# A change to a kernel

A Trainium2 kernel in raw Bass. Each change is traced through the code before it is run; then its result is given, and at the end why.

## The inputs

From the reference program:

~~~python
kernel_name = 'mk_vit_tower_postln_d2_tok_img512_r4_1fc5e0'
~~~

The reference program's inputs, by name, type and shape:

~~~text
x: float32 [32, 3, 96, 96]
L0_tok_W_main: float32 [64, 768]
L0_tok_b_main: float32 [64]
L0_tok_W_sx: float32 [16, 768]
L0_tok_b_sx: float32 [16]
L0_tok_W_sy: float32 [16, 768]
L0_tok_b_sy: float32 [16]
L0_tok_ln_g: float32 [128]
L0_tok_ln_b: float32 [128]
L0_attn_ke_w1: float32 [128, 128]
L0_attn_ke_b1: float32 [128]
L0_attn_ke_w2: float32 [128, 64]
L0_attn_ke_b2: float32 [64]
L0_attn_qe_w1: float32 [128, 128]
L0_attn_qe_b1: float32 [128]
L0_attn_qe_w2: float32 [128, 64]
L0_attn_qe_b2: float32 [64]
L0_attn_amp_w: float32 [128, 64]
L0_attn_amp_b: float32 [64]
L0_attn_v_w: float32 [128, 128]
L0_attn_v_b: float32 [128]
L0_attn_ln_g: float32 [128]
L0_attn_ln_b: float32 [128]
L0_attn_out_w: float32 [128, 128]
L0_attn_out_b: float32 [128]
L0_ffn_gamma: float32 [128]
L0_ffn_beta: float32 [128]
L0_ffn_Wd: float32 [64, 128, 128]
L0_ffn_spline_bases: float32 [64, 128, 16]
L0_ffn_spline_slopes: float32 [64, 128, 16]
L0_ffn_Wu: float32 [64, 128, 128]
L0_ffn_scale: float32 [64]
L1_attn_W_qkvb: float32 [1544, 128]
L1_attn_W_o: float32 [128, 512]
L1_attn_ln_g: float32 [128]
L1_attn_ln_b: float32 [128]
L1_ffn_gate_w: float32 [8, 128]
L1_ffn_w1: float32 [8, 512, 128]
L1_ffn_w2: float32 [8, 128, 512]
L1_ffn_w3: float32 [8, 512, 128]
L1_ffn_sw1: float32 [512, 128]
L1_ffn_sw2: float32 [128, 512]
~~~

## The kernel

This version passes the check below. Parts that the changes do not touch are left out, as marked.

~~~python
from contextlib import ExitStack
import concourse.bass as bass
from concourse import mybir
from concourse.alu_op_type import AluOpType as ALU
F32 = mybir.dt.float32
BF16 = mybir.dt.bfloat16
I32 = mybir.dt.int32
U8 = mybir.dt.uint8
ACT = mybir.ActivationFunctionType
X = mybir.AxisListType.X
D = 128
NIMG, NPATCH = 32, 36
TI = 11
PI = 3 * NPATCH
# ... lines 15 to 24 stand in the diff
E0, E1 = 64, 8
GRID = 16
NH, HD = 8, 64
# ... lines 28 to 30 left out
TILES4 = [(0, 4), (4, 8), (8, 11)]
TILES9 = [(0, 4), (4, 8), (8, 9)]
# ... lines 33 to 35 left out
ROWS = ["tok_g", "tok_b", "v_b", "out_b", "l1_g", "l1_b"]
# ... lines 37 to 43 left out
CAT, NCONST = places()
def vit_kernel(nc, A, out, stop=99, dbg=None):
    with ExitStack() as ctx:
        def sb(name, shape, dt=F32):
            return ctx.enter_context(nc.sbuf_tensor(name, shape, dt))
        cst = sb("cst", [128, NCONST])
        C = {n: cst[:, a:b] for n, (a, b) in CAT.items()}
        rows = sb("rows", [128, len(ROWS) * 128])
        R = {n: rows[:, i * 128:(i + 1) * 128] for i, n in enumerate(ROWS)}
# ... lines 53 to 60 stand in the diff
        regW = sb("regW", [128, 2 * E0 * 128])
        wd, wu = regW[:, 0:E0 * 128], regW[:, E0 * 128:]
        W1 = E1 * INNER
# ... lines 64 to 70 stand in the diff
        B = [sb(f"B{i}", [128, NI if i < 4 else N + 128]) for i in range(6)]
        HA = sb("HA", [128, TI, 128])
        HB = sb("HB", [128, TI, 128])
        stats = sb("stats", [128, TI, 6])
        mv = sb("mv", [128, TI, 2])
        rstd = sb("rstd", [128, TI])
        mhalf = sb("mhalf", [128, TI])
# ... lines 78 to 92 left out
        pos = sb("pos", [128, NT])
# ... lines 94 to 123 left out
        beta = sb("beta", [128, NT, NH])
# ... lines 125 to 131 left out
        ps = ctx.enter_context(nc.psum_tensor("ps", [128, 4096], F32))
        def bank(b, n=512, p=128):
            return ps[0:p, b * 512:b * 512 + n]
        S = {}
# ... lines 136 to 144 stand in the diff
             "accs_copied", "hn_ready", "posrow_ready")
        sems("tab_split", "tab_high", "tab_low", "tab_ps", "tab_used", "mask_ready", "mask_used", "hs_ready", "h2_ready", "h2T_ready", "rows_used")
        sems("qk_ps", "v_ps", "relu_done", "vb_done", "prod_done", "ft_ps", "ft_done", "gram_ps", "nt_done", "gram_used", "beta_ps", "beta_done", "xT_ps", "xT_done",
             "n_ps", "n_done", "w_done", "n2_ps", "n2_done", "a_ps", "a_done", "n4_done", "x_ps", "x8_done", "e_ps", "m_ps", "m_done", "masks_done", "grams_copied", "e_done",
             "d_done", "t_ps", "o_ps", "o_done", "ot_ps", "ot_done", "y_ps", "y_done", "l1_step", "rv_done", "scales_done")
        sems("h3_ready", "h3T_ready", "gate_ps", "s1_ps", "s1_used", "sh_ps", "up_ps", "silu_done", "up_used", "g_done",
             "y1_ps", "y1_copied", "ov_up_ready", "ov_down_ready", "ffn_wd_used", "h3T_ps", "top_ready", "wtop_exp", "es_copied")
        block = ctx.enter_context(nc.Block())
        count = {}
# ... lines 154 to 163 left out
        def post(ins, name):
            ins.then_inc(S[name], 1)
            count[name] = count.get(name, 0) + 1
# ... lines 167 to 177 stand in the diff
                   nt_done=4, grams_copied=4, masks_done=4, n_ps=2, n_done=2, w_done=2, n2_ps=2, n2_done=2, a_ps=2, a_done=2,
# ... lines 179 to 185 left out
        SHARED = [(i, *cg) for i, cg in enumerate([(c, g) for c in range(4) for g in range(2)] + [(c, 2) for c in range(4)])]
        def shared_bank(n):
            return (5 if n < 8 else 6) + n % 2
        def wait_tile(eng, j):
            return lambda name, c: eng.wait_ge(S[name], j * PER[name] + c)
        @block.sync
        def _(sp):
# ... lines 193 to 201 stand in the diff
            load(scale_row[:], A["scale"].partition_broadcast(128), "in_const")
            load(attw[:], A["attw"], "in_att")
            load(wd, A["wd"], "in_wd")
            load(wu, A["wu"], "in_wu")
# ... lines 206 to 212 stand in the diff
                sp.wait_ge(S["win_ps"], 2 * (HG + LG))
                for dst, n in ((w1, "w1"), (sw1, "sw1"), (sw2, "sw2")):
                    load(dst, A[n], "in_ffn")
                sp.wait_ge(S["y_done"], NT - 1)
                sp.wait_ge(S["v_ps"], NT)
                sp.wait_ge(S["masks_done"], 4 * NT)
                load(w3, A["w3"], "in_ffn2")
                load(w2, A["w2"], "in_ffn2")
            if stop < 5:
# ... lines 222 to 231 stand in the diff
                sp.dma_start(dbg[:, 0:N], HA[:, 0:NT, :].rearrange("p a b -> p (a b)")).then_inc(S["stored"], 16)
            elif stop == 4:
                sp.wait_ge(S["h3_ready"], NT)
                sp.dma_start(dbg[:, 0:N], HB[:, 0:NT, :].rearrange("p a b -> p (a b)")).then_inc(S["stored"], 16)
            else:
                sp.wait_ge(S["y_final"], NT)
                sp.dma_start(out, HA[:, 0:NT, :]).then_inc(S["stored"], 16)
            sp.wait_ge(S["stored"], 16)
# ... lines 240 to 349 stand in the diff
                    for i in range(j + 1):
# ... lines 351 to 364 left out
                for j in range(NT):
# ... lines 366 to 375 left out
                    if j == 6:
                        pe.wait_ge(S["pair_cols"], r + 1)
                        for c in range(2):
# ... lines 379 to 395 stand in the diff
                    pe.wait_ge(S["unsort_used"], n - 2)
# ... lines 397 to 657 left out
                return
# ... lines 659 to 666 stand in the diff
            def up(k):
# ... lines 668 to 705 left out
                unsort(1, i)
# ... lines 707 to 780 stand in the diff
            def posrow(r, o):
                act.wait_ge(S["rows_ps"], r + 1)
                post(nc.scalar.activation(B[3][:, 0:N], ps[:, o:o + N], ACT.Copy), "posrow_ready")
# ... lines 784 to 799 left out
            act.wait_ge(S["pairs_ready"], 1)
            post(nc.scalar.activation(B[4][:, 0:N].rearrange("p (g n) -> p g n", g=3),
                                      ps[:, 1536:3072].rearrange("p (g n) -> p g n", g=3)[:, :, 0:384], ACT.Identity,
                                      scale=Cc["gamma"], bias=Cc["beta"]), "sorted_ready")
# ... lines 804 to 860 left out
            def shared_up(n):
                _, c, g = SHARED[n]
# ... lines 863 to 878 left out
            for j in range(NT):
# ... lines 880 to 896 left out
                for h in range(2):
                    w("e_ps", h + 1)
                    nc.scalar.activation(first[:, 4 * h:4 * h + 4, :], bank(E_BANK[h], 256).rearrange("p (h e) -> p h e", h=4),
                                         ACT.Copy).then_inc(S["e_done"], 1)
# ... lines 901 to 916 left out
                nc.scalar.activation(outT, bank(OT_BANK), ACT.Copy).then_inc(S["ot_done"], 1)
# ... lines 918 to 921 left out
# ... lines 922 to 931 stand in the diff
# ... lines 932 to 957 left out
        def _(pool):
# ... lines 959 to 978 stand in the diff
            post(nc.gpsimd.tensor_tensor(tab_lo, tab[0:E0, :], tab_lo, ALU.subtract), "tab_split")
            pool.wait_ge(S["in_wd"], 16)
            pool.wait_ge(S["in_wu"], 16)
            pool.wait_ge(S["pairs_ready"], 1)
# ... lines 983 to 1000 left out
            def gram_masks(j, q):
# ... lines 1002 to 1005 left out
                nc.gpsimd.tensor_tensor(smm[j % 2][:, two, :], grams[:, q % 2, :, 128:256],
                                        C["maskS"].unsqueeze(1).to_broadcast([128, 2, 128]), ALU.mult).then_inc(S["masks_done"], 1)
            for j in range(NT + 2):
# ... lines 1009 to 1018 left out
                if j < NT:
# ... lines 1020 to 1022 left out
                    nc.gpsimd.tensor_tensor(hb[:, j % 2, :], HA[:, j, :], R["l1_b"], ALU.add).then_inc(S["hb_ready"], 1)
            if stop > 4:
                unsort(3 * NT)
        @block.vector
# ... lines 1027 to 1079 stand in the diff
                step(nc.vector.tensor_scalar(tmp, src, 0.0, times, ALU.is_gt, ALU.mult))
                step(nc.vector.tensor_scalar(src, src, 0.0, times, ALU.is_lt, ALU.mult))
                step(nc.vector.tensor_tensor(dst, tmp, src, ALU.subtract))
            sign(tsig8[:], tsum[:], srow[:], 8.0)
# ... lines 1084 to 1132 stand in the diff
            step(nc.vector.tensor_reduce(kmax[:], key[:], X, ALU.max))
            step(nc.vector.tensor_tensor(oh[:, :, 0, :], key[:], kmax[:].unsqueeze(2).to_broadcast([128, NT, E0]), ALU.is_equal))
# ... lines 1135 to 1179 left out
                done(dve, nc.vector.tensor_copy(ovx[0:1, :], ps[0:1, 512:512 + NOV]), "pairs_ready")
# ... lines 1181 to 1235 left out
            for g in range(1, GRID):
                m = masks[:, g % 2, :]
                dve.wait_ge(S["mask_ready"], g)
                for c in range(3):
# ... lines 1240 to 1243 left out
                    src = ps[:, o:o + 1024].rearrange("p (v n) -> p v n", v=2)[:, :, 0:384]
                    dst = picked[:, :, c * 384:(c + 1) * 384]
# ... lines 1246 to 1260 left out
            def own(ins):
# ... lines 1262 to 1404 left out
def pack(a):
# ... lines 1406 to 1433 stand in the diff
            "l1_g": a["L1_attn_ln_g"], "l1_b": a["L1_attn_ln_b"]}
    o["rows"] = np.concatenate([rows[n] for n in ROWS])
# ... lines 1436 to 1481 left out
def kernel(**inputs):
# ... lines 1483 to 1487 left out
    A = {k: nc.dram_tensor(f"in_{k}", v.shape, F32, kind="ExternalInput").ap() for k, v in packed.items()}
# ... lines 1489 to 1492 left out
~~~

## The check

Each version is built for the chip and then run in the instruction-level simulator with its race detector on. The run must end, and the outputs must be finite and agree with the reference within bounds. A version can fail by a data race, a semaphore race, a deadlock, NaN or inf, wrong values, a read of memory that it has not written, or a refusal by the build. The simulator fills memory that was never written with NaN and refuses most reads of bytes that still belong to an earlier tile. The race detector takes semaphore waits and drains, with what follows from them, as order. Queue order serves between TensorE's matmuls and transposes, except in the row-tile case below; on another engine it does not order a compute instruction's write after an earlier compute instruction's read, whatever the distance. It also counts as data races, when nothing orders them, two engines on one PSUM bank and 32-partition quadrant, reads included; two matmuls from different row tiles of one tiling mode into one bank and quadrant; and two Pool instructions in which different Q7 cores both read or both write the same 16 partitions, the cores being counted from each operand's start partition. A wait on an engine's compute instruction covers its earlier compute instructions. Most reads of SBUF or PSUM bytes last written under another tensor's name are refused, padding included.

## Change 1, to the kernel above

~~~diff
--- before.py
+++ after.py
@@ -15,10 +15,7 @@
 NI = TI * PI
 NT = 9
 N = NT * 128
-IMG = 12 * 12
-KF = 96
-NBLK = (NIMG + 1) * IMG
-CH = 396
+KC = 6
 EPS = 1e-5
 PI32 = 3.1415927410125732
 BELOW1 = 0.99999994
@@ -53,8 +50,8 @@
         scale_row = sb("scale_row", [128, E0])
         cols = sb("cols", [128, len(COLS)])
         Cc = {n: cols[:, i:i + 1] for i, n in enumerate(COLS)}
-        regA = sb("regA", [128, 2 * NBLK])
-        blocks = regA[0:KF, :].rearrange("p (k n) -> p k n", k=2)
+        regA = sb("regA", [128, 9504])
+        patches = regA[:, 0:KC * NI].rearrange("p (k n) -> p k n", k=KC)
         tab = regA[:, 0:4096]
         tab_hi = regA[:, 4096:6144].bitcast(BF16)
         tab_lo = regA[0:E0, 6144:8192].bitcast(BF16)
@@ -64,7 +61,7 @@
         w1, w3, w2 = regW[:, 0:W1], regW[:, W1:2 * W1], regW[:, 2 * W1:3 * W1]
         sw1, sw2 = regW[:, 3 * W1:3 * W1 + INNER], regW[:, 3 * W1 + INNER:3 * W1 + 2 * INNER]
         gate = sb("gate", [128, E1])
-        tokw = sb("tokw", [KF, 8 * 256])
+        tokw = sb("tokw", [128, KC * 256])
         attw = sb("attw", [128, 7 * 128])
         qkvw = sb("qkvw", [128, 3 * 512 + 8])
         wo = sb("wo", [128, 4 * 128])
@@ -136,9 +133,9 @@
         def sems(*names):
             for n in names:
                 S[n] = ctx.enter_context(nc.semaphore(n))
-        sems("in_const", "in_tok", "in_blocks0", "in_blocks1", "in_blocks2", "in_wd", "in_wu", "in_att", "in_tab", "in_qkv", "in_ffn", "in_ffn2", "stored")
+        sems("in_const", "in_tok", "in_patches0", "in_patches1", "in_patches2", "in_wd", "in_wu", "in_att", "in_tab", "in_qkv", "in_ffn", "in_ffn2", "stored")
         sems("dve_step", "act_step", "pool_step", "consts_made", "pads_zero", "var_ready", "rstd_ready")
-        sems("tok_ps", "tok_own", "tok_used", "h0_ready", "job_ps", "job_used", "z0_ready", "phase_held", "kq_ready", "score_ready",
+        sems("tok_ps", "tok_own", "tok_used", "h0_ready", "job_ps", "job_act", "job_dve", "z_abs", "ln_ready", "phase_abs", "phase_held", "sines", "kq_ready",
              "retr_ready", "h1_ready", "h1b_ready", "z1_ready", "dve_h1b", "tab_rest", "y_final", "sgT_ready", "sig_ready", "key_ps", "key_used")
         sems("oh_ready", "rank_ps", "cnt_ready", "start_ps", "route_cols", "rows_ps", "pair_cols", "late_ps", "slots_ready", "pairs_ps", "pairs_ready",
              "perm_made", "perm_used", "unperm_made", "unsort_ps", "unsort_used", "tile_var", "tile_rstd", "hb_ready", "twice_ready", "sorted_ps", "sorted_ready", "win_ps", "upper_ps", "win_copied", "upper_copied", "upper_ready", "merged", "u_ready", "cell_ready", "first_cells", "cells_free", "ov0_ready", "yT_ps",
@@ -167,11 +164,21 @@
         def done(eng, ins, name):
             post(ins, name)
             eng.wait_ge(S[name], count[name])
-        J = {}
-        jn = 0
-        for what in ["tokT", "h0T", "w1k", "w1q", "amp", "w2k", "w2q", "v", "score", "retr", "rnT", "att", "h1T", "h1B", "z1T"]:
-            J[what] = jn
-            jn += 3
+        JOBS = [("tokT", 0, "act"), ("tokT", 1, "act"), ("h0T", 0, "act"), ("w1k", 0, "act"), ("w1q", 0, "act"), ("tokT", 2, "act"),
+                ("amp", 0, "dve"), ("v", 0, "dve"), ("h0T", 1, "act"), ("w1k", 1, "act"), ("w1q", 1, "act"), ("amp", 1, "dve"),
+                ("v", 1, "dve"), ("h0T", 2, "act"), ("w1k", 2, "act"), ("w1q", 2, "act"), ("amp", 2, "dve"), ("v", 2, "dve")]
+        JOBS += [("w2k", g, "act") for g in range(3)] + [("w2q", g, "act") for g in range(3)]
+        JOBS += [("score", 0, "dve"), ("retr", 0, "dve"), ("score", 1, "dve"), ("retr", 1, "dve"), ("rnT", 0, "act"), ("att", 0, "dve"),
+                 ("score", 2, "dve"), ("retr", 2, "dve"), ("rnT", 1, "act"), ("att", 1, "dve"), ("rnT", 2, "act"), ("att", 2, "dve")]
+        JOBS += [(what, g, "act") for what in ("h1T", "h1B", "z1T") for g in range(3)]
+        JOB = {(what, g): n for n, (what, g, _) in enumerate(JOBS)}
+        def wait_used(eng, n):
+            mine = JOBS[n][2]
+            eng.wait_ge(S["job_" + mine], sum(j[2] == mine for j in JOBS[:n + 1]))
+        def wait_full(eng, what, g):
+            n = JOB[what, g]
+            eng.wait_ge(S["job_ps"], n + 1)
+            return job_bank(n)
         def job_bank(n):
             return ((n + 6) % 8) * 512
         PER = dict(qk_ps=1, v_ps=1, relu_done=1, vb_done=1, prod_done=1, ft_ps=8, ft_done=8, gram_ps=4,
@@ -193,9 +200,8 @@
             def load(dst, src, name):
                 sp.dma_start(dst, src).then_inc(S[name], 16)
             load(tokw[:], A["tokw"], "in_tok")
-            for c in range(3):
-                a, b = 11 * IMG * c, 11 * IMG * (c + 1)
-                load(blocks[:, :, a:b], A["blocks"][:, :, a:b], f"in_blocks{c}")
+            for g, (a, b) in enumerate(TILES4):
+                load(patches[:, :, a * PI:b * PI], A["patches"][:, :, a * PI:b * PI], f"in_patches{g}")
             load(rows[:], A["rows"].partition_broadcast(128), "in_const")
             load(cst[:], A["consts"], "in_const")
             load(cols[:], A["cols"], "in_const")
@@ -206,7 +212,7 @@
             load(qkvw[:], A["qkvw"], "in_qkv")
             load(wo[:], A["wo"], "in_qkv")
             load(gate[:], A["gate"], "in_qkv")
-            sp.wait_ge(S["tok_ps"], 3)
+            sp.wait_ge(S["tok_ps"], 6)
             load(tab[0:E0, :], A["tab"], "in_tab")
             load(tab[E0:128, :], A["tab"], "in_tab")
             if stop > 3:
@@ -222,10 +228,10 @@
                 for n, v in (("in_wd", 16), ("in_wu", 16), ("in_att", 16), ("in_tab", 32), ("in_qkv", 48)):
                     sp.wait_ge(S[n], v)
             if stop == 1:
-                sp.wait_ge(S["h0_ready"], 1)
+                sp.wait_ge(S["h0_ready"], 3)
                 sp.dma_start(dbg[0:PI, :], HA[0:PI, :, :].rearrange("p a b -> p (a b)")).then_inc(S["stored"], 16)
             elif stop == 2:
-                sp.wait_ge(S["h1b_ready"], 3)
+                wait_used(sp, JOB["h1B", 2])
                 sp.dma_start(dbg[:, 0:N], HB[:, 0:NT, :].rearrange("p a b -> p (a b)")).then_inc(S["stored"], 16)
             elif stop == 3:
                 sp.wait_ge(S["h2_ready"], NT)
@@ -240,110 +246,134 @@
         @block.tensor
         def _(pe):
             I = C["ident"]
-            pe.wait_ge(S["in_tok"], 16)
-            for c in range(3):
-                pe.wait_ge(S[f"in_blocks{c}"], 16)
-                n = 0
-                for y in range(2):
-                    for x in range(2):
-                        for k in range(2):
-                            v = blocks[:, k, c * 11 * IMG:(c + 1) * 11 * IMG]
-                            v = v.rearrange("p (m y j x) -> p y x m j", y=2, x=2, j=6)[:, y, x]
-                            for i in range(2):
-                                o = (2 * c + i) * 512
-                                last = nc.tensor.matmul(ps[:, o:o + CH], tokw[:, n * 256 + i * 128:n * 256 + i * 128 + 128], v,
-                                                        start=(n == 0), stop=(n == 7))
-                            n += 1
+            def tokenize(g, far):
+                a, b = TILES4[g]
+                w = (b - a) * PI
+                for k in range(KC):
+                    last = nc.tensor.matmul(ps[:, (2 * g + far) * 512:(2 * g + far) * 512 + w],
+                                            tokw[:, k * 256 + far * 128:k * 256 + far * 128 + 128],
+                                            patches[:, k, a * PI:b * PI], start=(k == 0), stop=(k == KC - 1))
                 post(last, "tok_ps")
-            def job(n):
+            def job(what, g):
+                n = JOB[what, g]
+                assert n == count.get("job_ps", 0)
                 if n >= 8:
-                    pe.wait_ge(S["job_used"], n - 7)
+                    wait_used(pe, n - 8)
+                elif n >= 6:
+                    pe.wait_ge(S["tok_used"], 3)
+                elif n >= 2:
+                    pe.wait_ge(S["tok_used"], 2)
                 return job_bank(n)
-            def tiles_T(what, src, p, groups, w):
-                for g, (a, b) in enumerate(groups):
-                    o = job(J[what] + g)
-                    for t in range(a, b):
-                        last = nc.tensor.transpose(ps[:, o + (t - a) * w:o + (t - a) * w + w], src[0:p, t, :], I[0:p, 0:p])
-                    post(last, "job_ps")
-            def columns(what, w, src, ready):
-                for g in range(3):
-                    o = job(J[what] + g)
-                    pe.wait_ge(S["job_used"], ready + g + 1)
-                    post(nc.tensor.matmul(ps[:, o:o + CH], w, src[:, g * CH:(g + 1) * CH], start=True, stop=True), "job_ps")
+            def tiles_T(what, g, src, p, groups, w):
+                a, b = groups[g]
+                o = job(what, g)
+                for t in range(a, b):
+                    last = nc.tensor.transpose(ps[:, o + (t - a) * w:o + (t - a) * w + w], src[0:p, t, :], I[0:p, 0:p])
+                post(last, "job_ps")
+            def columns(what, g, w, src):
+                a, b = TILES4[g]
+                o = job(what, g)
+                post(nc.tensor.matmul(ps[:, o:o + (b - a) * PI], w, src[:, a * PI:b * PI], start=True, stop=True), "job_ps")
+            def rows_of(what, g, left, right):
+                a, b = TILES4[g]
+                o = job(what, g)
+                for t in range(a, b):
+                    r = right(t)
+                    w = r.shape[-1]
+                    last = nc.tensor.matmul(ps[0:PI, o + (t - a) * w:o + (t - a + 1) * w], left(t), r, start=True, stop=True)
+                post(last, "job_ps")
+            def tile_of(buf, p=128):
+                return lambda t: buf[0:p, t * PI:(t + 1) * PI]
             def att_w(i):
                 return attw[:, i * 128:(i + 1) * 128]
-            pe.wait_ge(S["in_const"], 64)
-            pe.wait_ge(S["tok_used"], 3)
-            for g, (a, b) in enumerate(TILES4):
-                o = job(J["tokT"] + g)
+            def tokens_back(g):
+                pe.wait_ge(S["tok_used"], g + 1)
+                if g == 0:
+                    pe.wait_ge(S["in_const"], 64)
+                a, b = TILES4[g]
+                o = job("tokT", g)
                 for t in range(a, b):
                     last = nc.tensor.transpose(ps[0:PI, o + (t - a) * 128:o + (t - a) * 128 + 128],
                                                B[1][:, t * PI:(t + 1) * PI], I)
                 post(last, "job_ps")
+            def first_layers(g):
+                pe.wait_ge(S["h0_ready"], g + 1)
+                if g == 0:
+                    pe.wait_ge(S["in_att"], 16)
+                tiles_T("h0T", g, HA, PI, TILES4, PI)
+                wait_used(pe, JOB["h0T", g])
+                columns("w1k", g, att_w(0), B[0])
+                columns("w1q", g, att_w(1), B[0])
+            def amplitudes_values(g):
+                columns("amp", g, att_w(4), B[0])
+                rows_of("v", g, tile_of(B[0]), lambda t: att_w(5))
+            pe.wait_ge(S["in_tok"], 16)
+            for g in range(3):
+                pe.wait_ge(S[f"in_patches{g}"], 16)
+                tokenize(g, 0)
+                if g:
+                    tokens_back(g - 1)
+                tokenize(g, 1)
             if stop == 1:
+                tokens_back(2)
                 return
-            pe.wait_ge(S["h0_ready"], 1)
-            tiles_T("h0T", HA, PI, TILES4, PI)
-            pe.wait_ge(S["in_att"], 16)
-            columns("w1k", att_w(0), B[0], J["h0T"])
-            columns("w1q", att_w(1), B[0], J["h0T"])
-            columns("amp", att_w(4), B[0], J["h0T"])
-            columns("w2k", att_w(2), B[1], J["w1k"])
-            columns("w2q", att_w(3), B[2], J["w1q"])
-            for g, (a, b) in enumerate(TILES4):
-                o = job(J["v"] + g)
-                for t in range(a, b):
-                    last = nc.tensor.matmul(ps[0:PI, o + (t - a) * 128:o + (t - a) * 128 + 128],
-                                            B[0][:, t * PI:(t + 1) * PI], att_w(5), start=True, stop=True)
-                post(last, "job_ps")
-            pe.wait_ge(S["kq_ready"], 2)
-            for g, (a, b) in enumerate(TILES4):
-                o = job(J["score"] + g)
-                for t in range(a, b):
-                    last = nc.tensor.matmul(ps[0:PI, o + (t - a) * PI:o + (t - a) * PI + PI],
-                                            B[3][:, t * PI:(t + 1) * PI], B[4][:, t * PI:(t + 1) * PI],
-                                            start=True, stop=True)
-                post(last, "job_ps")
-            for g, (a, b) in enumerate(TILES4):
-                o = job(J["retr"] + g)
-                pe.wait_ge(S["score_ready"], g + 1)
-                if g == 0:
-                    pe.wait_ge(S["z0_ready"], 1)
-                for t in range(a, b):
-                    last = nc.tensor.matmul(ps[0:PI, o + (t - a) * 128:o + (t - a) * 128 + 128],
-                                            B[5][0:PI, t * PI:(t + 1) * PI], HB[0:PI, t, :], start=True, stop=True)
-                post(last, "job_ps")
-            pe.wait_ge(S["retr_ready"], 1)
-            tiles_T("rnT", HB, PI, TILES4, PI)
-            for g, (a, b) in enumerate(TILES4):
-                o = job(J["att"] + g)
-                if g == 0:
-                    pe.wait_ge(S["job_used"], J["rnT"] + 3)
-                for t in range(a, b):
-                    last = nc.tensor.matmul(ps[0:PI, o + (t - a) * 128:o + (t - a) * 128 + 128],
-                                            B[1][:, t * PI:(t + 1) * PI], att_w(6), start=True, stop=True)
-                post(last, "job_ps")
-            pe.wait_ge(S["h1_ready"], 1)
-            tiles_T("h1T", HA, PI, TILES4, PI)
-            for g, (a, b) in enumerate(TILES9):
-                o = job(J["h1B"] + g)
-                if g == 0:
-                    pe.wait_ge(S["job_used"], J["h1T"] + 3)
-                for t in range(a, b):
-                    last = nc.tensor.transpose(ps[:, o + (t - a) * 128:o + (t - a) * 128 + 128],
-                                               B[0][:, t * 128:(t + 1) * 128], I)
-                post(last, "job_ps")
+            first_layers(0)
+            tokens_back(2)
+            amplitudes_values(0)
+            first_layers(1)
+            amplitudes_values(1)
+            first_layers(2)
+            amplitudes_values(2)
+            for g in range(3):
+                wait_used(pe, JOB["w1k", g])
+                columns("w2k", g, att_w(2), B[1])
+            for g in range(3):
+                wait_used(pe, JOB["w1q", g])
+                columns("w2q", g, att_w(3), B[2])
+            def score(g):
+                pe.wait_ge(S["kq_ready"], g + 1)
+                rows_of("score", g, tile_of(B[3]), tile_of(B[4]))
+            def retrieve(g):
+                wait_used(pe, JOB["score", g])
+                wait_used(pe, JOB["v", g])
+                rows_of("retr", g, tile_of(B[5], PI), lambda t: HB[0:PI, t, :])
+            def out_layer(g):
+                pe.wait_ge(S["retr_ready"], g + 1)
+                tiles_T("rnT", g, HB, PI, TILES4, PI)
+                wait_used(pe, JOB["rnT", g])
+                rows_of("att", g, tile_of(B[1]), lambda t: att_w(6))
+            score(0)
+            retrieve(0)
+            score(1)
+            retrieve(1)
+            out_layer(0)
+            score(2)
+            retrieve(2)
+            out_layer(1)
+            out_layer(2)
+            for g in range(3):
+                pe.wait_ge(S["h1_ready"], g + 1)
+                tiles_T("h1T", g, HA, PI, TILES4, PI)
+            wait_used(pe, JOB["h1T", 2])
+            for g in range(3):
+                tiles_T("h1B", g, B[0][:, 0:N].rearrange("p (t n) -> p t n", n=128), 128, TILES9, 128)
             if stop == 2:
                 return
             pe.wait_ge(S["z1_ready"], 1)
-            tiles_T("z1T", HA, 128, TILES9, 128)
+            for g in range(3):
+                tiles_T("z1T", g, HA, 128, TILES9, 128)
             pe.wait_ge(S["sig_ready"], 1)
-            pe.wait_ge(S["job_used"], J["z1T"] + 3)
+            wait_used(pe, JOB["z1T", 2])
             for t in range(NT):
                 for i, w in enumerate((tsig8, csigb)):
                     last = nc.tensor.matmul(ps[:, t * E0:(t + 1) * E0], sgT[:, t * 128:(t + 1) * 128], w[:],
                                             start=(i == 0), stop=(i == 1))
             post(last, "key_ps")
+            def position_rows(o):
+                for j in range(NT):
+                    last = nc.tensor.matmul(ps[:, o + j * 128:o + (j + 1) * 128], pos[:, j:j + 1].to_broadcast([128, 128]),
+                                            I, start=True, stop=True)
+                post(last, "rows_ps")
             def route_and_sort(E, r, dup, src, meanwhile=lambda n: None):
                 pe.wait_ge(S["oh_ready"], r + 1)
                 for j in range(NT):
@@ -379,17 +409,15 @@
                             last = nc.tensor.matmul(ps[0:1, 512 + c * 128:512 + c * 128 + NOV], small[0:NOV, 9 + c:10 + c],
                                                     I[0:NOV, 0:NOV], start=True, stop=True)
                         post(last, "pairs_ps")
+                    if j == NT - 1 and r == 1:
+                        pe.wait_ge(S["pairs_ready"], 2)
+                        position_rows(0)
                     n = r * NT + j
                     pe.wait_ge(S["perm_made"], n + 1)
                     for g in range(3):
                         last = nc.tensor.matmul(ps[:, 1536 + g * 512:1536 + g * 512 + 384], src[:, j, :],
                                                 B[1 + j % 2][:, g * 384:(g + 1) * 384], start=(j == 0), stop=(j == NT - 1))
                     post(last, "perm_used")
-            def position_rows(o):
-                for j in range(NT):
-                    last = nc.tensor.matmul(ps[:, o + j * 128:o + (j + 1) * 128], pos[:, j:j + 1].to_broadcast([128, 128]),
-                                            I, start=True, stop=True)
-                post(last, "rows_ps")
             def unsort(r, i):
                 n = r * NT + i
                 if i >= 3:
@@ -659,8 +687,6 @@
             ffn_tokens_T(1)
             gate_logits(1)
             route_and_sort(E1, 1, 1, HB, shared_up)
-            pe.wait_ge(S["pairs_ready"], 2)
-            position_rows(0)
             pe.wait_ge(S["in_ffn2"], 32)
             pe.wait_ge(S["sorted_ready"], 2)
             pe.wait_ge(S["posrow_ready"], 2)
@@ -707,74 +733,72 @@
         @block.scalar
         def _(act):
             act.wait_ge(S["in_const"], 64)
-            for c in range(3):
-                act.wait_ge(S["tok_ps"], c + 1)
-                post(nc.scalar.activation(B[1][:, c * CH:(c + 1) * CH], ps[:, 2 * c * 512:2 * c * 512 + CH], ACT.Identity,
+            def own_channels(g):
+                a, b = TILES4[g]
+                act.wait_ge(S["tok_ps"], 2 * g + 2)
+                post(nc.scalar.activation(B[1][:, a * PI:b * PI], ps[:, 2 * g * 512:2 * g * 512 + (b - a) * PI], ACT.Identity,
                                           bias=Cc["tok_bias"]), "tok_own")
-            def consume(n):
-                act.wait_ge(S["job_ps"], n + 1)
-                return job_bank(n)
-            def columns(what, dst, func, **kw):
-                for g in range(3):
-                    o = consume(J[what] + g)
-                    post(nc.scalar.activation(dst[:, g * CH:(g + 1) * CH], ps[:, o:o + CH], func, **kw), "job_used")
-            for g, (a, b) in enumerate(TILES4):
-                o = consume(J["tokT"] + g)
+            def tokens_back(g):
+                a, b = TILES4[g]
+                o = wait_full(act, "tokT", g)
                 v = ps[0:PI, o:o + (b - a) * 128].rearrange("p (t q r e) -> p r t q e", q=4, r=2, e=16)
                 nc.scalar.activation(HA[0:PI, a:b, 0:64].rearrange("p t (q e) -> p t q e", e=16), v[:, 1], ACT.Copy)
-                post(nc.scalar.activation(HA[0:PI, a:b, 64:128].rearrange("p t (q e) -> p t q e", e=16), v[:, 0], ACT.Copy), "job_used")
+                post(nc.scalar.activation(HA[0:PI, a:b, 64:128].rearrange("p t (q e) -> p t q e", e=16), v[:, 0], ACT.Copy), "job_act")
+            def columns(what, g, dst, func, **kw):
+                a, b = TILES4[g]
+                o = wait_full(act, what, g)
+                post(nc.scalar.activation(dst[:, a * PI:b * PI], ps[:, o:o + (b - a) * PI], func, **kw), "job_act")
+            def first_layers(g):
+                columns("h0T", g, B[0], ACT.Copy)
+                columns("w1k", g, B[1], ACT.Gelu, bias=Cc["ke_b1"])
+                columns("w1q", g, B[2], ACT.Gelu, bias=Cc["qe_b1"])
+            own_channels(0)
+            own_channels(1)
+            tokens_back(0)
+            own_channels(2)
+            tokens_back(1)
             if stop == 1:
+                tokens_back(2)
                 return
-            for g, (a, b) in enumerate(TILES4):
-                o = consume(J["h0T"] + g)
-                post(nc.scalar.activation(B[0][:, a * PI:b * PI], ps[:, o:o + (b - a) * PI], ACT.Copy), "job_used")
-            columns("w1k", B[1], ACT.Gelu, bias=Cc["ke_b1"])
-            columns("w1q", B[2], ACT.Gelu, bias=Cc["qe_b1"])
-            columns("amp", B[5], ACT.Identity, bias=Cc["amp_b"])
-            columns("w2k", B[3], ACT.Tanh, bias=Cc["ke_b2"])
-            columns("w2q", B[4], ACT.Tanh, bias=Cc["qe_b2"])
-            for g, (a, b) in enumerate(TILES4):
-                o = consume(J["v"] + g)
-                post(nc.scalar.activation(HB[0:PI, a:b, :], ps[0:PI, o:o + (b - a) * 128].rearrange("p (t d) -> p t d", d=128),
-                                          ACT.Copy), "job_used")
-            act.wait_ge(S["job_used"], J["v"] + 3)
+            first_layers(0)
+            tokens_back(2)
+            first_layers(1)
+            first_layers(2)
+            wait_used(act, JOB["amp", 2])
+            done(act, nc.scalar.activation(B[0][:], B[5][:, 0:NI], ACT.Abs), "z_abs")
+            done(act, nc.scalar.activation(B[0][:], B[0][:], ACT.Exp, scale=-1.0), "z_abs")
+            post(nc.scalar.activation(B[0][:], B[0][:], ACT.Ln, bias=C["one"]), "ln_ready")
+            for what, dst, bias in (("w2k", B[3], "ke_b2"), ("w2q", B[4], "qe_b2")):
+                for g in range(3):
+                    columns(what, g, dst, ACT.Tanh, bias=Cc[bias])
+            wait_used(act, JOB["w2q", 2])
             for i in range(2):
-                done(act, nc.scalar.activation(B[3 + i][0:64, 0:NI], B[3 + i][0:64, 0:NI], ACT.Abs), "act_step")
-                act.wait_ge(S["phase_held"], i + 1)
-                done(act, nc.scalar.activation(B[3 + i][:, 0:NI], B[3 + i][:, 0:NI], ACT.Sin, bias=C["sin_bias"], scale=C["sin_scale"]), "act_step")
-            done(act, nc.scalar.activation(B[1][:], B[5][:, 0:NI], ACT.Abs), "act_step")
-            done(act, nc.scalar.activation(B[1][:], B[1][:], ACT.Exp, scale=-1.0), "act_step")
-            done(act, nc.scalar.activation(B[1][:], B[1][:], ACT.Ln, bias=C["one"]), "act_step")
-            assert count["act_step"] == 7
+                done(act, nc.scalar.activation(B[3 + i][0:64, 0:NI], B[3 + i][0:64, 0:NI], ACT.Abs), "phase_abs")
+            act.wait_ge(S["phase_held"], 2)
+            for a, b in TILES4:
+                for i in range(2):
+                    v = B[3 + i][:, a * PI:b * PI]
+                    post(nc.scalar.activation(v, v, ACT.Sin, bias=C["sin_bias"], scale=C["sin_scale"]), "sines")
             act.wait_ge(S["in_tab"], 32)
             nc.scalar.activation(tab_hi, tab, ACT.Copy).then_inc(S["tab_high"], 1)
-            for g, (a, b) in enumerate(TILES4):
-                o = consume(J["rnT"] + g)
-                if g == 0:
-                    act.wait_ge(S["job_used"], J["rnT"])
-                    act.wait_ge(S["kq_ready"], 2)
-                post(nc.scalar.activation(B[1][:, a * PI:b * PI], ps[:, o:o + (b - a) * PI], ACT.Identity,
-                                          scale=Cc["ln_g"], bias=Cc["ln_b"]), "job_used")
+            for g in range(3):
+                columns("rnT", g, B[1], ACT.Identity, scale=Cc["ln_g"], bias=Cc["ln_b"])
             view = B[0][:, 0:N].rearrange("p (q b) -> p b q", b=NIMG)
             for g, (a, b) in enumerate(TILES4):
-                o = consume(J["h1T"] + g)
-                if g == 0:
-                    act.wait_ge(S["job_used"], J["h1T"])
+                o = wait_full(act, "h1T", g)
                 n = min(3 * b, NIMG) - 3 * a
                 post(nc.scalar.activation(view[:, 3 * a:3 * a + n, :],
-                                          ps[:, o:o + n * NPATCH].rearrange("p (b q) -> p b q", q=NPATCH), ACT.Copy), "job_used")
+                                          ps[:, o:o + n * NPATCH].rearrange("p (b q) -> p b q", q=NPATCH), ACT.Copy), "job_act")
             for g, (a, b) in enumerate(TILES9):
-                o = consume(J["h1B"] + g)
-                last = nc.scalar.activation(HB[:, a:b, :], ps[:, o:o + (b - a) * 128].rearrange("p (t d) -> p t d", d=128), ACT.Copy)
-                post(last, "h1b_ready")
-            act.wait_ge(S["h1b_ready"], 3)
-            act.wait_ge(S["dve_h1b"], 1)
+                o = wait_full(act, "h1B", g)
+                post(nc.scalar.activation(HB[:, a:b, :], ps[:, o:o + (b - a) * 128].rearrange("p (t d) -> p t d", d=128), ACT.Copy),
+                     "job_act")
             if stop == 2:
                 return
             for g, (a, b) in enumerate(TILES9):
-                o = consume(J["z1T"] + g)
+                o = wait_full(act, "z1T", g)
                 post(nc.scalar.activation(sgT[:, a * 128:b * 128], ps[:, o:o + (b - a) * 128], ACT.Sign,
-                                          scale=Cc["gamma"], bias=Cc["beta"]), "job_used")
+                                          scale=Cc["gamma"], bias=Cc["beta"]), "job_act")
             act.wait_ge(S["tab_rest"], 1)
             nc.scalar.activation(tab_hi[E0:128, :], tab[E0:128, :], ACT.Copy)
             nc.scalar.activation(tab_lo, tab[0:E0, :], ACT.Copy).then_inc(S["tab_low"], 1)
@@ -922,10 +946,10 @@
             ffn_tokens_T(1)
             for n in range(8, 12):
                 shared_up(n)
+            posrow(1, 0)
             act.wait_ge(S["perm_used"], 2 * NT)
             post(nc.scalar.activation(B[4][:, 0:N].rearrange("p (g n) -> p g n", g=3),
                                       ps[:, 1536:3072].rearrange("p (g n) -> p g n", g=3)[:, :, 0:384], ACT.Copy), "sorted_ready")
-            posrow(1, 0)
             starts, places = [], []
             def silu(k):
                 act.wait_ge(S["up_ps"], k + 1)
@@ -959,20 +983,22 @@
             done(pool, nc.gpsimd.memset(mhalf[:], -0.5), "pool_step")
             nc.gpsimd.memset(zb[:], 0.0).then_inc(S["consts_made"], 1)
             nc.gpsimd.memset(oneb[:], 1.0).then_inc(S["consts_made"], 1)
-            def inv_sqrt(n, p, t):
+            def inv_sqrt(p, a, b):
+                n = count.get("rstd_ready", 0) + 1
                 pool.wait_ge(S["var_ready"], n)
-                post(nc.gpsimd.tensor_tensor(rstd[0:p, 0:t], rstd[0:p, 0:t], mhalf[0:p, 0:t], ALU.pow), "rstd_ready")
+                post(nc.gpsimd.tensor_tensor(rstd[0:p, a:b], rstd[0:p, a:b], mhalf[0:p, a:b], ALU.pow), "rstd_ready")
             nc.gpsimd.memset(B[4][:, NI:], 0.0).then_inc(S["pads_zero"], 1)
-            inv_sqrt(1, PI, TI)
+            for a, b in TILES4:
+                inv_sqrt(PI, a, b)
             if stop == 1:
                 return
-            pool.wait_ge(S["tok_ps"], 3)
+            pool.wait_ge(S["tok_ps"], 6)
             nc.gpsimd.memset(B5u, 0.0).then_inc(S["upper_ready"], 1)
-            inv_sqrt(2, PI, TI)
-            inv_sqrt(3, PI, TI)
+            for g in (0, 1, 0, 2, 1, 2):
+                inv_sqrt(PI, *TILES4[g])
             if stop == 2:
                 return
-            inv_sqrt(4, 128, NT)
+            inv_sqrt(128, 0, NT)
             pool.wait_ge(S["tab_high"], 1)
             nc.gpsimd.tensor_tensor(tab, tab, tab_hi, ALU.subtract).then_inc(S["tab_rest"], 1)
             pool.wait_ge(S["tab_low"], 1)
@@ -1027,53 +1053,66 @@
         def _(dve):
             def step(ins):
                 done(dve, ins, "dve_step")
-            def norm(src, dst, p, t, n, stats_done=False):
-                if not stats_done:
-                    for i in range(t):
-                        last = nc.vector.bn_stats(stats[0:p, i, :], src[0:p, i, :])
-                    step(last)
-                for i in range(t):
+            def norm(src, dst, p, a, b):
+                for i in range(a, b):
+                    last = nc.vector.bn_stats(stats[0:p, i, :], src[0:p, i, :])
+                step(last)
+                for i in range(a, b):
                     last = nc.vector.bn_aggr(mv[0:p, i, :], stats[0:p, i, :])
                 step(last)
-                post(nc.vector.tensor_scalar(rstd[0:p, 0:t], mv[0:p, 0:t, 1], EPS, None, ALU.add), "var_ready")
-                dve.wait_ge(S["rstd_ready"], n)
-                for i in range(t):
+                post(nc.vector.tensor_scalar(rstd[0:p, a:b], mv[0:p, a:b, 1], EPS, None, ALU.add), "var_ready")
+                dve.wait_ge(S["rstd_ready"], count["var_ready"])
+                for i in range(a, b):
                     last = nc.vector.tensor_scalar(dst[0:p, i, :], src[0:p, i, :], mv[0:p, i, 0:1], rstd[0:p, i:i + 1],
                                                    ALU.subtract, ALU.mult)
                 return last
             def over_tiles(row, p, t):
                 return row[0:p, :].unsqueeze(1).to_broadcast([p, t, 128])
-            def affine(buf, p, t, g, b, name):
-                step(nc.vector.tensor_tensor(buf[0:p, 0:t, :], buf[0:p, 0:t, :], over_tiles(g, p, t), ALU.mult))
-                done(dve, nc.vector.tensor_tensor(buf[0:p, 0:t, :], buf[0:p, 0:t, :], over_tiles(b, p, t), ALU.add), name)
             dve.wait_ge(S["in_const"], 64)
             nc.vector.tensor_copy(trib[:], C["triS"]).then_inc(S["consts_made"], 1)
-            for c in range(3):
-                dve.wait_ge(S["tok_own"], c + 1)
-                own = B[1][:, c * CH:(c + 1) * CH]
-                far = ps[:, (2 * c + 1) * 512:(2 * c + 1) * 512 + CH]
+            def shifted_channels(g):
+                a, b = TILES4[g]
+                dve.wait_ge(S["tok_own"], g + 1)
+                own = B[1][:, a * PI:b * PI]
+                far = ps[:, (2 * g + 1) * 512:(2 * g + 1) * 512 + (b - a) * PI]
                 for q in range(4):
                     p = slice(32 * q, 32 * q + 16)
                     if q < 2:
-                        a, b = own[p].rearrange("p (m j) -> p m j", j=6), far[p].rearrange("p (m j) -> p m j", j=6)
+                        x, y = own[p].rearrange("p (m j) -> p m j", j=6), far[p].rearrange("p (m j) -> p m j", j=6)
                     else:
-                        a, b = own[p].rearrange("p (b i) -> p b i", i=36), far[p].rearrange("p (b i) -> p b i", i=36)
+                        x, y = own[p].rearrange("p (b i) -> p b i", i=36), far[p].rearrange("p (b i) -> p b i", i=36)
                     s1 = 1 if q < 2 else 6
                     if q % 2 == 0:
-                        a, b = a[:, :, :-s1], b[:, :, s1:]
+                        x, y = x[:, :, :-s1], y[:, :, s1:]
                     else:
-                        a, b = a[:, :, s1:], b[:, :, :-s1]
-                    last = nc.vector.tensor_tensor(a, b, a, ALU.add)
+                        x, y = x[:, :, s1:], y[:, :, :-s1]
+                    last = nc.vector.tensor_tensor(x, y, x, ALU.add)
                 post(last, "tok_used")
-            dve.wait_ge(S["job_used"], J["tokT"] + 3)
-            step(norm(HA, HA, PI, TI, 1))
-            affine(HA, PI, TI, R["tok_g"], R["tok_b"], "h0_ready")
+            def token_norm(g):
+                a, b = TILES4[g]
+                wait_used(dve, JOB["tokT", g])
+                step(norm(HA, HA, PI, a, b))
+                h = HA[0:PI, a:b, :]
+                step(nc.vector.tensor_tensor(h, h, over_tiles(R["tok_g"], PI, b - a), ALU.mult))
+                post(nc.vector.tensor_tensor(h, h, over_tiles(R["tok_b"], PI, b - a), ALU.add), "h0_ready")
+            def amplitudes_values(g):
+                a, b = TILES4[g]
+                o = wait_full(dve, "amp", g)
+                post(nc.vector.tensor_scalar(B[5][:, a * PI:b * PI], ps[:, o:o + (b - a) * PI], Cc["amp_b"], None, ALU.add), "job_dve")
+                o = wait_full(dve, "v", g)
+                post(nc.vector.tensor_tensor(HB[0:PI, a:b, :], ps[0:PI, o:o + (b - a) * 128].rearrange("p (t d) -> p t d", d=128),
+                                             over_tiles(R["v_b"], PI, b - a), ALU.add), "job_dve")
+            shifted_channels(0)
+            shifted_channels(1)
+            token_norm(0)
+            shifted_channels(2)
+            token_norm(1)
+            token_norm(2)
             if stop == 1:
+                dve.wait_ge(S["h0_ready"], 3)
                 return
-            def phase(i):
-                dve.wait_ge(S["job_used"], J["w2k"] + 3 * i + 3)
-                b = B[3 + i]
-                done(dve, nc.vector.tensor_scalar(b[64:128, 0:NI], b[64:128, 0:NI], BELOW1, -BELOW1, ALU.min, ALU.max), "phase_held")
+            for g in range(3):
+                amplitudes_values(g)
             dve.wait_ge(S["in_wd"], 16)
             step(nc.vector.tensor_reduce(tsum[:], wd.rearrange("p (t h) -> p t h", h=128), X, ALU.add))
             def sign(dst, src, tmp, times):
@@ -1084,49 +1123,52 @@
             step(nc.vector.tensor_reduce(csum[:], tsig8[:].rearrange("p (c j) -> p c j", j=8), X, ALU.add))
             sign(small[:, 8:16], csum[:], small[:, 0:8], 8.0 * 4096.0)
             done(dve, nc.vector.tensor_copy(csigb[:].rearrange("p (c j) -> p c j", j=8), small[:, 8:16].unsqueeze(2).to_broadcast([128, 8, 8])), "sig_ready")
-            phase(0)
-            phase(1)
-            dve.wait_ge(S["act_step"], 7)
-            step(nc.vector.scalar_tensor_tensor(B[1][:], B[5][:, 0:NI], 0.0, B[1][:], ALU.max, ALU.add))
+            dve.wait_ge(S["ln_ready"], 1)
+            step(nc.vector.scalar_tensor_tensor(B[0][:], B[5][:, 0:NI], 0.0, B[0][:], ALU.max, ALU.add))
             for i in range(2):
-                done(dve, nc.vector.scalar_tensor_tensor(B[3 + i][:, 0:NI], B[1][:], 0.1, B[3 + i][:, 0:NI], ALU.add, ALU.mult), "kq_ready")
-            dve.wait_ge(S["job_used"], J["v"] + 3)
-            done(dve, nc.vector.tensor_tensor(HB[0:PI, :, :], HB[0:PI, :, :], over_tiles(R["v_b"], PI, TI), ALU.add), "z0_ready")
-            for g, (a, b) in enumerate(TILES4):
-                n = J["score"] + g
-                dve.wait_ge(S["job_ps"], n + 1)
-                o = job_bank(n)
-                done(dve, nc.vector.tensor_tensor(B[5][0:PI, a * PI:b * PI].rearrange("p (t l) -> p t l", l=PI),
-                                                  ps[0:PI, o:o + (b - a) * PI].rearrange("p (t l) -> p t l", l=PI),
-                                                  C["maskimg"][0:PI, :].unsqueeze(1).to_broadcast([PI, b - a, PI]), ALU.mult), "score_ready")
-                dve.sem_inc(S["job_used"], 1)
-            for g, (a, b) in enumerate(TILES4):
-                n = J["retr"] + g
-                dve.wait_ge(S["job_ps"], n + 1)
-                if g == 0:
-                    dve.wait_ge(S["job_ps"], J["retr"] + 3)
-                o = job_bank(n)
-                done(dve, nc.vector.tensor_scalar(HB[0:PI, a:b, :], ps[0:PI, o:o + (b - a) * 128].rearrange("p (t d) -> p t d", d=128),
-                                                  C["invnorm"][0:PI, :], None, ALU.mult), "dve_step")
-                dve.sem_inc(S["job_used"], 1)
-            done(dve, norm(HB, HB, PI, TI, 2), "retr_ready")
-            for g, (a, b) in enumerate(TILES4):
-                n = J["att"] + g
-                dve.wait_ge(S["job_ps"], n + 1)
-                o = job_bank(n)
-                step(nc.vector.scalar_tensor_tensor(HA[0:PI, a:b, :], HA[0:PI, a:b, :], 2.0,
-                                                    ps[0:PI, o:o + (b - a) * 128].rearrange("p (t d) -> p t d", d=128),
-                                                    ALU.mult, ALU.add))
-                dve.sem_inc(S["job_used"], 1)
-            step(nc.vector.tensor_tensor(HA[0:PI, :, :], HA[0:PI, :, :], over_tiles(R["out_b"], PI, TI), ALU.add))
-            done(dve, norm(HA, HA, PI, TI, 3), "h1_ready")
-            dve.wait_ge(S["h1b_ready"], 3)
-            dve.sem_inc(S["job_used"], 3)
-            dve.sem_inc(S["dve_h1b"], 1)
+                wait_used(dve, JOB["w2q" if i else "w2k", 2])
+                held = B[3 + i][64:128, 0:NI]
+                post(nc.vector.tensor_scalar(held, held, BELOW1, -BELOW1, ALU.min, ALU.max), "phase_held")
+            def keys_queries(g):
+                a, b = TILES4[g]
+                c = slice(a * PI, b * PI)
+                for i in range(2):
+                    dve.wait_ge(S["sines"], 2 * g + i + 1)
+                    last = nc.vector.scalar_tensor_tensor(B[3 + i][:, c], B[0][:, c], 0.1, B[3 + i][:, c], ALU.add, ALU.mult)
+                post(last, "kq_ready")
+            def retrieval(g):
+                a, b = TILES4[g]
+                o = wait_full(dve, "score", g)
+                post(nc.vector.tensor_tensor(B[5][0:PI, a * PI:b * PI].rearrange("p (t l) -> p t l", l=PI),
+                                             ps[0:PI, o:o + (b - a) * PI].rearrange("p (t l) -> p t l", l=PI),
+                                             C["maskimg"][0:PI, :].unsqueeze(1).to_broadcast([PI, b - a, PI]), ALU.mult), "job_dve")
+                o = wait_full(dve, "retr", g)
+                post(nc.vector.tensor_scalar(HB[0:PI, a:b, :], ps[0:PI, o:o + (b - a) * 128].rearrange("p (t d) -> p t d", d=128),
+                                             C["invnorm"][0:PI, :], None, ALU.mult), "job_dve")
+                wait_used(dve, JOB["retr", g])
+                post(norm(HB, HB, PI, a, b), "retr_ready")
+            def attention_out(g):
+                a, b = TILES4[g]
+                h = HA[0:PI, a:b, :]
+                o = wait_full(dve, "att", g)
+                post(nc.vector.scalar_tensor_tensor(h, h, 2.0, ps[0:PI, o:o + (b - a) * 128].rearrange("p (t d) -> p t d", d=128),
+                                                    ALU.mult, ALU.add), "job_dve")
+                wait_used(dve, JOB["att", g])
+                step(nc.vector.tensor_tensor(h, h, over_tiles(R["out_b"], PI, b - a), ALU.add))
+                post(norm(HA, HA, PI, a, b), "h1_ready")
+            keys_queries(0)
+            keys_queries(1)
+            keys_queries(2)
+            retrieval(0)
+            retrieval(1)
+            attention_out(0)
+            retrieval(2)
+            attention_out(1)
+            attention_out(2)
             if stop == 2:
                 return
-            dve.wait_ge(S["job_used"], J["h1T"] + 3)
-            done(dve, norm(HB, HA, 128, NT, 4), "z1_ready")
+            wait_used(dve, JOB["h1B", 2])
+            done(dve, norm(HB, HA, 128, 0, NT), "z1_ready")
             dve.wait_ge(S["key_ps"], 1)
             step(nc.vector.tensor_tensor(key[:], ps[:, 0:NT * E0].rearrange("p (t e) -> p t e", e=E0),
                                          C["keybias"].unsqueeze(1).to_broadcast([128, NT, E0]), ALU.add))
@@ -1406,28 +1448,27 @@
     import numpy as np
     f = np.float32
     o = {}
-    x = a["x"].reshape(NIMG, 3, 12, 8, 12, 2, 4)
-    v = np.zeros((3, 8, 4, 2, NIMG + 1, 12, 12), f)
-    v[:, :, :, :, :NIMG] = x.transpose(1, 3, 6, 5, 0, 2, 4)
-    o["blocks"] = v.reshape(KF, 2, NBLK)
-    def part(w, hy, hx, k):
-        w = w.reshape(-1, 3, 2, 8, 2, 2, 4)
-        return w[:, :, hy, :, hx, k, :].transpose(1, 2, 3, 0).reshape(KF, -1)
-    wm, wx, wy = a["L0_tok_W_main"], a["L0_tok_W_sx"], a["L0_tok_W_sy"]
-    tokw = np.zeros((KF, 8, 2, 4, 2, 16), f)
-    n = 0
-    for hy in range(2):
-        for hx in range(2):
-            for k in range(2):
-                own, far = tokw[:, n, 0], tokw[:, n, 1]
-                own[:, :, 1] = part(wm, hy, hx, k).reshape(KF, 4, 16)
-                own[:, 1 - hx, 0] = part(wx, hy, 1 - hx, k)
-                own[:, 3 - hy, 0] = part(wy, 1 - hy, hx, k)
-                far[:, hx, 0] = part(wx, hy, 1 - hx, k)
-                far[:, 2 + hy, 0] = part(wy, 1 - hy, hx, k)
-                n += 1
-    tokw = tokw.reshape(KF, -1)
-    o["tokw"] = tokw
+    def patch_pixels(v):
+        v = v.reshape(-1, 3, 2, 8, 2, 8).transpose(0, 2, 4, 1, 3, 5)
+        return v.reshape(len(v), 768)
+    def chunks(v):
+        return v.T.reshape(KC, 128, -1).transpose(1, 0, 2)
+    x = a["x"].reshape(NIMG, 3, 6, 16, 6, 16).transpose(0, 2, 4, 1, 3, 5).reshape(-1, 3, 16, 16)
+    v = np.zeros((NI, 768), f)
+    v[:NIMG * NPATCH] = patch_pixels(x)
+    o["patches"] = chunks(v)
+    wm, wx, wy = (a[n].reshape(-1, 3, 16, 16) for n in ("L0_tok_W_main", "L0_tok_W_sx", "L0_tok_W_sy"))
+    w = np.zeros((2, 4, 2, 16, 3, 16, 16), f)
+    w[0, :, 1] = wm.reshape(4, 16, 3, 16, 16)
+    w[0, 0, 0, ..., 8:] = wx[..., :8]
+    w[1, 0, 0, ..., :8] = wx[..., 8:]
+    w[0, 1, 0, ..., :8] = wx[..., 8:]
+    w[1, 1, 0, ..., 8:] = wx[..., :8]
+    w[0, 2, 0, :, :, 8:] = wy[:, :, :8]
+    w[1, 2, 0, :, :, :8] = wy[:, :, 8:]
+    w[0, 3, 0, :, :, :8] = wy[:, :, 8:]
+    w[1, 3, 0, :, :, 8:] = wy[:, :, :8]
+    o["tokw"] = chunks(patch_pixels(w)).reshape(128, -1)
     bm, bx, by = (a[n].reshape(-1, 16) for n in ("L0_tok_b_main", "L0_tok_b_sx", "L0_tok_b_sy"))
     bs = np.concatenate([bx, bx, by, by])
     rows = {"tok_g": a["L0_tok_ln_g"], "tok_b": a["L0_tok_ln_b"], "v_b": a["L0_attn_v_b"], "out_b": a["L0_attn_out_b"],
~~~

### Trace

1. The diff, hunk by hunk.
 - Constants: the block constants go and `KC = 6` comes in.
 - `regA` is `[128, 9504]`, with `patches` over its first 7128 columns. `tokw` is `[128, 1536]`.
 - Semaphores: `in_patches0..2`, `job_act`, `job_dve`, `z_abs`, `ln_ready`, `phase_abs` and `sines` replace `job_used` and others.
 - `JOBS`, `JOB`, `wait_used` and `wait_full` replace the `J` numbering.
 - SP: patches load in three groups, and tab loads wait for `tok_ps` 6.
 - PE: tokenizing, transposes and attention go group by group. `position_rows` for r == 1 moves inside the sort.
 - ACT: new order. Softplus now works in `B[0]` instead of `B[1]`. `posrow(1, 0)` moves up.
 - Pool: `inv_sqrt` works per group.
 - DVE: `norm` takes `a, b`, and amp and v are evacuated on DVE.
 - Host packing: `patches` and `tokw`.

2. Space. 2*NBLK was 2*33*144 = 9504, so `regA` keeps its size. `KC*NI` = 6*1188 = 7128 fits. `tokw` falls from 8192 to 6144 bytes per partition. SBUF shrinks.

3. Tokenizer banks. `(2 * g + far) * 512` gives banks 0 to 5, with widths 432, 432 and 324, each within 512. The contraction is over 128 partitions and six chunks, with start at k = 0. ACT reads bank 2g and DVE reads bank 2g+1, which are different banks.

4. Job banks, `(n + 6) % 8`. tokT0 and tokT1 take 6 and 7. Jobs 2 to 5 take banks 0 to 3 and wait for `tok_used` 2. Jobs 6 and 7 take banks 4 and 5 and wait for `tok_used` 3. Is ACT's read of the own bank covered? DVE posts `tok_used` only after `dve.wait_ge(S["tok_own"], g + 1)`, so that wait carries it. Job 8 waits for job 0's consumer, job 14 for amp0, job 17 for job 9 (w1k1), and job 42 for job 34. Every reuse has its wait.

5. Does the issue order match `JOBS`, as the assert requires? PE issues tokT0, tokT1, then 2, 3, 4, then tokT2 (5), amp0, v0 (6, 7), 8 to 10, 11 and 12, 13 to 15, 16 and 17, then w2k and w2q. After that come score0, retr0, score1, retr1, rnT0, att0, score2, retr2, rnT1, att1, rnT2, att2. This agrees with the list. ACT and DVE consume their own jobs in list order: DVE goes amp0, v0, …, v2, score0, retr0, score1, retr1, att0, score2, retr2, att1, att2. The counts in `wait_used` are therefore right.

6. Deadlock at the start? PE's `tokens_back(0)` needs `tok_used` 1, which needs ACT's `own_channels(0)` (`tok_ps` 2) and DVE's `shifted_channels(0)`; both come first in their queues. `own_channels(2)` needs `tok_ps` 6, which follows `tokens_back(1)` on PE and so needs `tok_used` 2, posted before `token_norm(0)`. `token_norm(2)` needs ACT's `tokens_back(2)`, which follows `first_layers(0)`. PE issues job 5 right after jobs 2 to 4. No cycle appears.

7. `rstd` order on Pool. After the three token groups it serves `(0, 1, 0, 2, 1, 2)`. DVE norms run retrieval 0, 1, attention 0, retrieval 2, attention 1, 2. They match. `mv[0:4]` is read by retrieval(0)'s norm and rewritten in attention_out(0); retrieval(1)'s `step` calls wait on later DVE instructions in between, so that overwrite is ordered.

8. `B[1]`: own channels, then Gelu of w1k. Group 2's Gelu waits for `job_ps` 15. PE's transposes of `B[1]` in tokT2 are job 5, earlier on PE, so the wait covers them.

9. `B[0]`: h0T copies, then softplus. Readers on PE are w1k, w1q, amp and v: `rows_of("v", g, tile_of(B[0]), lambda t: att_w(5))` takes `B[0]` as stationary operand. ACT overwrites all of it with `nc.scalar.activation(B[0][:], B[5][:, 0:NI], ACT.Abs)`. Which wait stands before that write? It is `wait_used(act, JOB["amp", 2])`. The DVE jobs in `JOBS[:17]` are amp0, v0, amp1, v1, amp2, so the wait is `job_dve >= 5`.

10. What does `job_dve` = 5 imply? It is posted by DVE's evacuation of amp2, which waited for `job_ps >= 17`. That covers PE up to amp2 (n = 16). The v2 matmuls are n = 17: they come after amp2 on PE and post `job_ps` 18. They read `B[0]` columns 864 to 1187, three tiles.

11. Does another wait on ACT cover v2? ACT's latest `job_ps` wait is w1q2, n = 15, value 16. The next is w2k0, n = 18, value 19, which comes after Abs, Exp and Ln have all been issued. Does v2 have to run before DVE posts amp2? DVE consumes amp2 first and waits for v2 only afterwards. In the other direction, v2 waits only for w1k1's consumer. So PE's read of `B[0]` and ACT's write to `B[0]` are unordered. The engines run in parallel and synchronize only through semaphores, as the Trainium skill's architecture overview says.

12. Is the overlap real in bytes? Abs writes columns 0 to 1187 on 128 partitions; v2 reads 864 to 1187 on 128 partitions. Yes. The removed ACT code waited on `J["v"] + 3` before its softplus, and that softplus wrote `B[1]`. The new wait covers `B[5]`'s producer but leaves out v, the last reader of `B[0]`.

13. Remaining places. `B[5]` scores overwrite softplus inputs after `ln_ready` and a `step`, so they are ordered. The phase clamp on partitions 64 to 127 and Abs on 0 to 63 are disjoint, and the Sin waits for `phase_held` 2. rnT writes to `B[1]` come after w2k by `job_ps`. h1T's write of `B[0]` follows the DVE readers through `kq_ready`, PE and `job_ps`. The moved `position_rows(0)` writes banks 0 to 2 while the sort accumulates in banks 3 to 5; other users of those banks are in lines left out.

14. Weighing. Steps 9 to 12 give a missing order on every schedule, since no chain of semaphores links v2's read with the Abs write. It is met early, before keys and queries. Wrong values would follow only if the timing lost the race, whereas the race detector needs only the missing order. The forecast is a data race on `B[0]`.

Verdict before the run: it fails with a data race (chance of passing: 5 in 100).

### Result

The version failed with a data race.

~~~text
RaceCondition: Single-core race (core 0)
WRITE(B0) without proper synchronization with prior op READ(B0) which is PE instruction #76, but this WRITE is only synchronized with PE instructions through #75.
Prior Instruction I-189 :  PE Matmult wait:S[job_act]>=8 out=[dt.float32@ps_set+3584:[[4096, 108], [1, 128]]] in=[dt.float32@attw_set+640:[[896, 128], [1, 128]], dt.float32@B0_set+864:[[1188, 128], [1, 108]]] start_tensor_calc=True stop_tensor_calc=True tile_size=(128, 128) tile_position=(0, 0) 
Current Instruction I-4444 : ACT Activation wait:S[job_dve]>=5 out=[dt.float32@B0_set:[[1188, 128], [1, 1188]]] in=[dt.float32@B5_set:[[1280, 128], [1, 1188]], 0, 1, 0] func=ActivationFunctionType.Abs  update:S[z_abs]++1
~~~

## Trying a fix

Steps 9 to 12 found this. I-189, PE #76, is the last v2 matmul, reading B0 from column 864; I-4444 is the Abs writing B0. Its job_dve>=5 reaches only PE #75. The repair must wait for v2's consumer, the sixth DVE job.

~~~diff
--- before.py
+++ after.py
@@ -765,5 +765,5 @@
             first_layers(1)
             first_layers(2)
-            wait_used(act, JOB["amp", 2])
+            wait_used(act, JOB["v", 2])
             done(act, nc.scalar.activation(B[0][:], B[5][:, 0:NI], ACT.Abs), "z_abs")
             done(act, nc.scalar.activation(B[0][:], B[0][:], ACT.Exp, scale=-1.0), "z_abs")
~~~

The wait becomes job_dve>=6, posted after DVE waited for job_ps 18, so every read of B[0] by v precedes Abs; amp2's write of B[5] is covered as the earlier DVE job. No cycle arises: what v2 needs from ACT, w1k1's consumer and the h0T2 copy among it, ACT issued before this wait. The printed reuses of B[0], B[1], B[5] and HB recount as ordered. What remains is a second fault behind the first, likely around the moved position rows, whose neighbours are left out. Chance of passing: 85 in 100.

The patched version passed the check.

The run confirms that the added order closes the race and that no second fault shows in the check; the patched version was not run on a chip. It cures the fault. "Is the last v2 matmul" is false: column 864 is tile 8, the first of three, and the last starts at 1080. "Must wait for v2's consumer" is too strong: a wait for `job_ps` 18 beside the old wait for amp2's consumer would do. The old wait must stay, since Abs reads what amp2's consumer wrote to `B[5]`. The patch gives up Abs overlapping DVE's v2 evacuation.

## Why change 1 failed

Engines are ordered only by semaphores, and unsynchronized access to one memory is a real hazard: the race report and the Trainium skill's architecture overview both rest on this. Before the change, the softplus wrote `B[1]`, after a wait on `J["v"] + 3`, so `B[0]` was left alone. A chip has the same missing order; whether v2's short reads would lose the race was not run.

The trace in hindsight. The forecast was right, and by the real cause. Steps 9 to 12 decided it, and they hold.

Step 13's doubt about the moved `position_rows(0)` rested on left-out lines. The patched version keeps that move and passes the check, which settles it for the checker only.

To carry over. When a rewrite points a computation's output at a buffer that other engines still read, list every reader of the old contents and check that the order before the first write covers the last reader on each engine, not just the producer of the new input.
